# A change to a kernel

A Trainium2 kernel in raw Bass. Each change is traced through the code before it is run; then its result is given, and at the end why.

## The inputs

From the reference program:

~~~python
kernel_name = 'mk_gps_d2_gnn_r8_e82bf4'
~~~

The reference program's inputs, by name, type and shape:

~~~text
x: float32 [6250, 256]
src: int32 [106250]
dst: int32 [106250]
L0_gnn_W1: float32 [256, 256]
L0_gnn_b1: float32 [256]
L0_gnn_W2: float32 [256, 256]
L0_gnn_b2: float32 [256]
L0_mix_Wqkv: float32 [768, 256]
L0_mix_bqkv: float32 [768]
L0_mix_Wproj: float32 [256, 256]
L0_mix_bproj: float32 [256]
L0_mix_temperature: float32 [1, 8, 1, 1]
L0_ffn_router_w: float32 [32, 256]
L0_ffn_router_b: float32 [32]
L0_ffn_W1: float32 [32, 256, 64]
L0_ffn_b1: float32 [32, 64]
L0_ffn_W2: float32 [32, 64, 256]
L0_ffn_b2: float32 [32, 256]
L1_gnn_W: float32 [256, 256]
L1_gnn_a_src: float32 [8, 32]
L1_gnn_a_dst: float32 [8, 32]
L1_mix_W_qkv: float32 [256, 768]
L1_mix_b_qkv: float32 [768]
L1_mix_W_out: float32 [256, 256]
L1_mix_b_out: float32 [256]
L1_ffn_gate_w: float32 [256, 8]
L1_ffn_gate_b: float32 [8]
L1_ffn_W1: float32 [8, 256, 512]
L1_ffn_b1: float32 [8, 512]
L1_ffn_W2: float32 [8, 512, 256]
L1_ffn_b2: float32 [8, 256]
~~~

## The kernel

This version passes the check below. Parts that the changes do not touch are left out, as marked.

~~~python
from collections import namedtuple
from contextlib import ExitStack, contextmanager
import concourse.bass as bass
from concourse import mybir
F32 = mybir.dt.float32
BF16 = mybir.dt.bfloat16
I32 = mybir.dt.int32
U32 = mybir.dt.uint32
ALU = mybir.AluOpType
ACT = mybir.ActivationFunctionType
AX = mybir.AxisListType
P = 128
N = 6250
D = 256
T = 50
NP = T * P
# ... lines 17 to 27 left out
AW = GW + 4
# ... lines 29 to 31 left out
def cut(buf, at, *dims):
    whole = buf[tuple([slice(None)] * len(buf.shape))]
    return bass.AP(whole.tensor, whole.offset + at, [list(whole.ap[0]), *[list(d) for d in dims]])
def sub(ap, at, *dims):
    return bass.AP(ap.tensor, ap.offset + at, [list(ap.ap[0]), *[list(d) for d in dims]])
def flat(buf, at, *dims):
    whole = buf[tuple([slice(None)] * len(buf.shape))]
    return bass.AP(whole.tensor, whole.offset + at, [list(d) for d in dims])
def own(nc, name):
    return f"{name}_{nc.next_id()}"
def done(n):
    return n + 3
def landed(i, k=1):
    return 16 * k * (i + 2)
# ... lines 46 to 48 left out
def phase(nc, names, dma_names=()):
    with ExitStack() as held:
        sems = [held.enter_context(nc.semaphore(own(nc, n))) for n in (*names, *dma_names)]
        yield held, sems
        with nc.Block() as block:
            @block.gpsimd
            def _(pool):
                for s in sems:
                    pool.sem_clear(s)
# ... lines 58 to 85 left out
            def _(pool):
                pool.iota(iota_i[:, :], pattern=[[1, P]], base=0, channel_multiplier=0).then_inc(s_iota, 1)
                pool.iota(col_i[:, :], pattern=[[1, 1]], base=0, channel_multiplier=1).then_inc(s_iota, 1)
                pool.iota(node_i[:, :], pattern=[[P, T]], base=0, channel_multiplier=1).then_inc(s_iota, 1)
                pool.memset(pad_i[:, :], PAD_NODE).then_inc(s_pad, 1)
                pool.wait_ge(s_z, 1)
                for a in range(AGGS):
                    pool.dma_start(g.agg[a][NP:AROWS, :], cut(g.WS, 0, [1, GW])).then_inc(g.s_c[a], 16)
# ... lines 94 to 128 left out
        s_st, s_mv, s_turn, s_keep, s_sd, s_rs = sems
# ... lines 130 to 155 left out
            def _(act):
                act.wait_ge(s_keep, T // G)
                act.activation(SD[:, :], cut(g.mv, 1, [2, T]), ACT.Sqrt, bias=g.eps[:, 0:1]).then_inc(s_sd, 1)
# ... lines 159 to 166 left out
    _, packs = nc.values_load_multi_w_load_instructions(
        g.windows[0:1, bass.ds(i * (U // PACK), U // PACK)], engines=(engine,), min_val=0, max_val=T ** PACK - 1)
# ... lines 169 to 173 left out
        def sb(name, shape, dt=F32):
            return held.enter_context(nc.sbuf_tensor(own(nc, name), shape, dt))
# ... lines 176 to 178 left out
        self.S = sb("same_src", [P, 2, BATCH, P], BF16)
# ... lines 180 to 186 left out
        self.R = sb("rows", [P, BATCH, GW])
        self.pm = held.enter_context(nc.psum_tensor(own(nc, "pm"), [P, 512], F32))
        self.pr = held.enter_context(nc.psum_tensor(own(nc, "pr"), [P, 2, 512], F32))
        self.sems = [held.enter_context(nc.semaphore(own(nc, n))) for n in (
            "s_oh", "s_dup", "s_i1", "s_i2", "s_idx", "s_m", "s_mt", "s_r", "s_rc", "s_tr", "s_go", "s_low", "s_b0", "s_b1")]
# ... lines 192 to 195 left out
            def _(sp):
                for s in self.s_b:
                    sp.sem_inc(s, 16)
            @block.vector
            def _(dve):
                dve.sem_inc(self.s_oh, U)
                dve.sem_inc(self.s_dup, U)
                for s in (self.s_idx, self.s_i1, self.s_i2):
                    dve.sem_inc(s, 2)
                dve.tensor_scalar(out=self.TR[:, :], in0=g.pcol[:, :], scalar1=float(NP), scalar2=None,
                                  op0=ALU.add).then_inc(self.s_tr, 1)
                dve.wait_ge(self.s_tr, 1)
            @block.scalar
            def _(act):
                act.sem_inc(self.s_mt, U)
                act.sem_inc(self.s_rc, U)
            @block.gpsimd
            def _(pool):
                pool.sem_inc(self.s_go, U)
            @block.tensor
            def _(pe):
                pe.sem_inc(self.s_m, U)
                pe.sem_inc(self.s_r, U)
# ... lines 219 to 229 left out
        last = k0 + BATCH - 1
# ... lines 231 to 304 left out
            def _(pool):
                for s in self.g.s_c:
                    pool.wait_ge(s, 16 * (STEPS // AGGS + 1))
                for s in self.sems:
                    pool.sem_clear(s)
# ... lines 310 to 313 left out
    first, last = slot * 2 * U // slots, (slot + 1) * 2 * U // slots
# ... lines 315 to 341 left out
    with phase(nc, names, ["s_w", "s_kv0", "s_kv1", "s_qo0", "s_qo1"]) as (held, sems):
# ... lines 343 to 346 left out
        def sb(name, shape, dt=F32):
            return held.enter_context(nc.sbuf_tensor(own(nc, name), shape, dt))
        W = sb("w_qkv", [P, 2, 4 * D])
        B = sb("b_qkv", [P, 3 * D])
        RB = sb("res_bias", [P, 3, D])
        C = sb("ss_scale", [P, 2 * H])
        F = sb("norm_scale", [P, 2 * H])
        XS = sb("xs", [P, 2, D])
        XT = sb("xt", [P, 2, D])
        QKV = sb("qkv", [P, 2, 3 * D])
        SQ = sb("sq", [P, 2, 2 * D])
        SS = sb("ss", [P, 2, 2 * H])
# ... lines 359 to 362 left out
        QK = sb("qk", [P, 2, 2 * D])
        QT = sb("qt", [P, 2, D])
        px = held.enter_context(nc.psum_tensor(own(nc, "px"), [P, 2, D], F32))
        pq = held.enter_context(nc.psum_tensor(own(nc, "pq"), [P, 2, 1024], F32))
# ... lines 367 to 499 left out
                def squares(i, u):
                    n = i * 2 + u
                    act.wait_ge(s_qkv, done(n))
                    act.wait_ge(s_ss, done(n - 2))
                    act.activation(SQ[:, u, :], QKV[:, u, 0:2 * D], ACT.Square).then_inc(s_sq, 1)
# ... lines 505 to 617 left out
    with phase(nc, names, ["s_l0", "s_l1"]) as (held, sems):
        s_dup, s_z, s_acc, s_zero, s_out, s_tp, s_m, s_l0, s_l1 = sems
        s_l = (s_l0, s_l1)
        def sb(name, shape, dt=F32):
            return held.enter_context(nc.sbuf_tensor(own(nc, name), shape, dt))
# ... lines 623 to 630 left out
        KV = sb("kv_in", [P, 2, 2, P])
# ... lines 632 to 635 left out
        S = sb("sums", [P, ZW + HD + 1])
        SX = sb("sums_by_head", [P, PAIRS + 1, P])
        acc = held.enter_context(nc.psum_tensor(own(nc, "acc"), [P, 2, 512], F32))
# ... lines 639 to 686 left out
            def _(pool):
                with pool.Fori(0, ROUNDS0) as a:
                    for m in range(4):
                        graph.pool_half(pool, first_turn + a * 2 + m // 2, m % 2)
# ... lines 691 to 769 left out
    with phase(nc, names, ["s_w", "s_l0", "s_l1"]) as (held, sems):
        s_go, s_turn, s_z, s_zr, s_u, s_t, s_d, s_d2, s_rec, s_ot, s_pp, s_add, s_w, s_l0, s_l1 = sems
        s_l = (s_l0, s_l1)
        def sb(name, shape, dt=F32):
            return held.enter_context(nc.sbuf_tensor(own(nc, name), shape, dt))
# ... lines 775 to 778 left out
        R = sb("turned", [P, 2, len(TURNED), M])
# ... lines 780 to 783 left out
        py = held.enter_context(nc.psum_tensor(own(nc, "py"), [P, 2, 512], F32))
# ... lines 785 to 871 left out
            def _(act):
                with act.Fori(0, T // 2) as i:
                    graph.scalar_steps(act, i + FIRST, 0, U)
            @block.gpsimd
            def _(pool):
                with pool.Fori(0, T // 2) as i:
                    for h in (0, 1):
                        graph.pool_half(pool, i + FIRST, h)
# ... lines 880 to 927 left out
def steps_phase(nc, g):
    names = ["s_iota", "s_row", "s_bc", "s_sb", "s_k", "s_tk", "s_gf", "s_tp", "s_out", "s_fin", "s_pk", "s_rf", "s_ne", "s_pen",
             "s_bs", "s_mv", "s_sd", "s_rs", "s_nb", "s_xv", "s_xa"]
    with phase(nc, names, ["s_in", "s_st", "s_w", "s_pn"]) as (held, sems):
# ... lines 932 to 934 left out
        def sb(name, shape, dt=F32):
            return held.enter_context(nc.sbuf_tensor(own(nc, name), shape, dt))
# ... lines 937 to 963 left out
        with nc.Block() as block:
            @block.sync
            def _(sp):
# ... lines 967 to 975 left out
                for to, of in ((g.sfirst, cut(ed, 0, [2, SCOLS])), (g.slast, cut(ed, 1, [2, SCOLS])),
                               (g.srel, cut(rf, 0, [P, SCOLS]))):
                    sp.dma_start(flat(to, 0, [1, P], [P, SCOLS]), of,
                                 allow_slow_non_contiguous=True).then_inc(s_pn, 16)
# ... lines 980 to 1100 left out
def mean0_phase(nc, g, w):
    names = ["s_a", "s_b", "s_cnt", "s_rec", "s_mn", "s_tp", "s_mt", "s_mm", "s_add"]
    with phase(nc, names, ["s_w", "s_l0", "s_l1"]) as (held, sems):
        s_a, s_b, s_cnt, s_rec, s_mn, s_tp, s_mt, s_mm, s_add, s_w, s_l0, s_l1 = sems
        s_l = (s_l0, s_l1)
        def sb(name, shape, dt=F32):
            return held.enter_context(nc.sbuf_tensor(own(nc, name), shape, dt))
# ... lines 1108 to 1170 left out
            def _(act):
                act.sem_inc(s_mt, 2)
                with act.Fori(0, T // 2) as i:
                    for u in (0, 1):
                        n = i * 2 + u
                        act.wait_ge(s_tp, done(n))
                        act.wait_ge(s_mm, done(n - 2))
                        act.activation(MT[:, u, :], pt[:, u, 0:D], ACT.Copy).then_inc(s_mt, 1)
# ... lines 1179 to 1201 left out
def attend1_phase(nc, g):
    with phase(nc, ["s_cnt", "s_rec", "s_mn", "s_add"]) as (held, sems):
        s_cnt, s_rec, s_mn, s_add = sems
# ... lines 1205 to 1230 left out
def route_phase(nc, g, w, layer, cfg):
    names = ["s_go", "s_xs", "s_keep", "s_xtp", "s_xt", "s_lp", "s_lg", "s_mx", "s_ix", "s_ef", "s_oh", "s_e", "s_sub",
             "s_ex", "s_sum", "s_ri"]
    with phase(nc, names, ["s_w"]) as (held, sems):
        (s_go, s_xs, s_keep, s_xtp, s_xt, s_lp, s_lg, s_mx, s_ix, s_ef, s_oh, s_e, s_sub, s_ex, s_sum, s_ri,
         s_w) = sems
        def sb(name, shape, dt=F32):
            return held.enter_context(nc.sbuf_tensor(own(nc, name), shape, dt))
# ... lines 1239 to 1242 left out
        XS = sb("xs", [P, 2, D])
        XT = sb("xt", [P, 2, D])
# ... lines 1245 to 1254 left out
            def _(sp):
                sp.dma_start(WR[:, :, :], router_w.rearrange("(c p) o -> p c o", p=P)).then_inc(s_w, 16)
                sp.dma_start(BR[:, :], router_b.partition_broadcast(P)).then_inc(s_w, 16)
# ... lines 1258 to 1327 left out
            def _(pool):
                pool.sem_inc(s_keep, 2)
                with pool.Fori(0, T // 2) as i:
                    for u in (0, 1):
                        n = i * 2 + u
                        pool.wait_ge(s_xs, done(n))
                        pool.tensor_copy(cut(g.XN, n * (AW if layer else GW), [1, D]), XS[:, u, :]).then_inc(s_keep, 1)
                pool.wait_ge(s_keep, done(T - 1))
# ... lines 1336 to 1365 left out
    with phase(nc, names, ["s_zero"]) as (held, sems):
# ... lines 1367 to 1369 left out
        def sb(name, shape, dt=F32):
            return held.enter_context(nc.sbuf_tensor(own(nc, name), shape, dt))
# ... lines 1372 to 1374 left out
        up = sb("before", [P, P], BF16)
# ... lines 1376 to 1396 left out
            def _(sp):
                sp.wait_ge(s_z, 1)
                for k in range(0, STEPS_E, 4):
                    m = min(4, STEPS_E - k)
                    sp.dma_start(flat(g.xe, k * P * D, [m * D, P], [1, m * D]), g.zeros[:, 0:m * D]).then_inc(s_zero, 16)
                sp.wait_ge(s_zero, 16 * -(-STEPS_E // 4))
# ... lines 1403 to 1467 left out
            def _(pe):
                pe.wait_ge(s_cn, 1)
                for lhs, to in ((up, pw), (one, pc)):
                    for a in range(0, C, 512):
                        b = min(a + 512, C)
                        last = pe.matmul(to[:, a:b], lhs[:, :], g.choice[:, a:b], start=True, stop=True)
                    last.then_inc(s_pw, 1)
                pe.wait_ge(s_ek, 2)
                pe.matmul(pc[0:1, 0:P], EK[:, :], g.ident[:, :], start=True, stop=True).then_inc(s_er, 1)
def experts_phase(nc, g, w, layer, cfg):
    names = ["s_go", "s_xp", "s_xt", "s_h", "s_hb", "s_ha", "s_hp", "s_ht", "s_y", "s_yo"]
    with phase(nc, names, ["s_w", "s_l0", "s_l1", "s_o0", "s_o1"]) as (held, sems):
        s_go, s_xp, s_xt, s_h, s_hb, s_ha, s_hp, s_ht, s_y, s_yo, s_w, s_l0, s_l1, s_o0, s_o1 = sems
        s_l, s_o = (s_l0, s_l1), (s_o0, s_o1)
        def sb(name, shape, dt=F32):
            return held.enter_context(nc.sbuf_tensor(own(nc, name), shape, dt))
        NE, HID, TURNS = cfg.experts, cfg.hidden, cfg.steps // 2
        HC = max(1, HID // P)
        HR = min(HID, P)
# ... lines 1487 to 1492 left out
        XT = sb("xt", [P, 2, D])
        HB = sb("hb", [P, 2, HID])
        HA = sb("ha", [P, 2, HID])
        HT = sb("ht", [HR, 2, HC * P])
# ... lines 1497 to 1500 left out
        py = held.enter_context(nc.psum_tensor(own(nc, "py"), [P, 2, 512], F32))
        w1, b1, w2, b2 = ((w.L0_ffn_W1, w.L0_ffn_b1, w.L0_ffn_W2, w.L0_ffn_b2) if layer == 0 else
                          (w.L1_ffn_W1, w.L1_ffn_b1, w.L1_ffn_W2, w.L1_ffn_b2))
        NWT = 16 * (4 + HC)
        with nc.Block() as block:
            @block.sync
            def _(sp):
# ... lines 1508 to 1519 left out
                def load(i):
                    for u in (0, 1):
                        k = i * 2 + u
                        sp.wait_ge(s_xp, done(k - 2))
                        sp.dma_start(XI[:, u, :], flat(g.xe, k * P * D, [D, P], [1, D])).then_inc(s_l[u], 16)
# ... lines 1525 to 1527 left out
            def _(act):
# ... lines 1529 to 1537 left out
                def store(i):
                    for u in (0, 1):
                        k = i * 2 + u
                        act.wait_ge(s_yo, done(k))
                        act.dma_start(flat(g.ye, k * P * D, [D, P], [1, D]), YO[:, u, :]).then_inc(s_o[u], 16)
# ... lines 1543 to 1663 left out
def merge_phase(nc, g, layer, cfg, out):
    names = ["s_add", "s_st", "s_mv", "s_sd", "s_rs"]
    with phase(nc, names, ["s_out"]) as (held, sems):
        s_add, s_st, s_mv, s_sd, s_rs, s_out = sems
# ... lines 1668 to 1674 left out
        with nc.Block() as block:
            @block.gpsimd
            def _(pool):
                for q in range(J):
                    if q >= RING:
                        pool.wait_ge(s_add, q - RING + 1)
                    j = (q % cfg.top) * T + q // cfg.top
                    pool.indirect_dma_start(
                        out=Y[:, q % RING, :], out_offset=None, in_=flat(g.ye, 0, [D, cfg.steps * P], [1, D]),
                        in_offset=bass.IndirectOffsetOnAxis(ap=g.rowi[:, j:j + 1], axis=0)).then_inc(s_g[q % RING], 16)
# ... lines 1685 to 1715 left out
                def _(act):
                    act.wait_ge(s_mv, T)
                    act.activation(SD[:, :], cut(g.mv, 1, [2, T]), ACT.Sqrt, bias=g.eps[:, 0:1]).then_inc(s_sd, 1)
            if layer:
                @block.sync
                def _(sp):
                    stores = 0
                    for t in range(0, FULL, OUT_T):
                        m = min(OUT_T, FULL - t)
                        sp.wait_ge(s_add, cfg.top * (t + m))
                        sp.dma_start(out[t * P:(t + m) * P, :].rearrange("(t p) d -> p t d", p=P),
                                     g.X[:, t:t + m, :]).then_inc(s_out, 16)
                        stores += 1
                    sp.wait_ge(s_add, cfg.top * (FULL + 1))
                    sp.dma_start(out[FULL * P:N, :], g.X[0:REST, FULL, :]).then_inc(s_out, 16)
# ... lines 1731 to 1740 stand in the diff
        LAST = T // 2 - 1
        W = sb("w_project", [P, 2, D])
        AB = sb("a_src", [P, D])
        XS = sb("xs", [P, 2, D])
        XT = sb("xt", [P, 2, D])
# ... lines 1746 to 1748 left out
        pp = held.enter_context(nc.psum_tensor(own(nc, "pp"), [P, 2, 512], F32))
        with nc.Block() as block:
            @block.sync
            def _(sp):
                for s in s_t:
                    sp.sem_inc(s, 16)
                for s in s_p:
# ... lines 1756 to 1761 stand in the diff
                        sp.wait_ge(s_pj, done(n))
                        sp.wait_ge(s_red, done(n))
                        sp.dma_start(flat(g.xp, n * P * XW, [XW, P], [1, XW]), PJ[:, u, :]).then_inc(s_p[u], 16)
                def turned(i):
                    for u in (0, 1):
                        n = i * 2 + u
                        sp.wait_ge(s_xt, done(n))
                        sp.dma_start(flat(g.xT, n * P * D, [D, P], [1, D]), XT[:, u, :]).then_inc(s_t[u], 16)
                turned(0)
                with sp.Fori(0, LAST) as i:
# ... lines 1772 to 1777 stand in the diff
                    sp.wait_ge(s, landed(LAST))
            @block.vector
            def _(dve):
                for s in (s_xs, s_as, s_red):
# ... lines 1782 to 1784 left out
                last.then_inc(s_pre, 1)
                dve.wait_ge(s_w, 32)
                def normed(i):
# ... lines 1788 to 1793 stand in the diff
                def scores(i):
                    for u in (0, 1):
                        n = i * 2 + u
                        dve.wait_ge(s_pj, done(n))
                        dve.wait_ge(s_red, done(n - 2))
# ... lines 1799 to 1802 left out
                    for u in (0, 1):
                        n = i * 2 + u
                        dve.wait_ge(s_as, done(n))
                        dve.tensor_reduce(out=PJ[:, u, AW:XW], in_=PA[:, u, :].rearrange("p (h d) -> p h d", d=HD),
                                          axis=AX.X, op=ALU.add).then_inc(s_red, 1)
                normed(0)
                normed(1)
                with dve.Fori(1, LAST) as i:
                    normed(i + 1)
# ... lines 1812 to 1817 stand in the diff
                    act.sem_inc(s, 2)
                act.wait_ge(s_pre, 1)
                def turned(i):
                    for u in (0, 1):
                        n = i * 2 + u
                        act.wait_ge(s_xtp, done(n))
                        act.wait_ge(s_pp, done(n - 2))
# ... lines 1825 to 1840 left out
            def _(pe):
# ... lines 1842 to 1852 left out
                def projected(i):
                    for u in (0, 1):
                        n = i * 2 + u
                        pe.wait_ge(s_xt, done(n))
                        pe.wait_ge(s_pj, done(n - 2))
                        for c in (0, 1):
                            last = pe.matmul(pp[:, u, 0:D], XT[:, u, c * P:(c + 1) * P], W[:, c, :],
                                             start=c == 0, stop=c == 1)
                        last.then_inc(s_pp, 1)
                turned(0)
                with pe.Fori(0, LAST) as i:
# ... lines 1864 to 1890 stand in the diff
        S4 = sb("sum4", [P, 2, 1])
        A = sb("a", [P, 2, 2])
        R = sb("r", [P, 2, 2])
        RT = sb("root", [P, 2, 1])
        M = sb("m", [P, 2, 1])
        M2 = sb("m2", [P, 2, 1])
        IM = sb("im", [P, 2, 1])
# ... lines 1898 to 1960 stand in the diff
                dve.tensor_scalar(out=MB[:, :], in0=MB[:, :], scalar1=1.0 / D, scalar2=None,
                                  op0=ALU.mult).then_inc(s_c2, 1)
                dve.wait_ge(s_c2, 1)
                for c in (0, 1):
                    for k in (0, 1):
                        dve.tensor_scalar(out=W[:, c, k * D:(k + 1) * D], in0=W[:, c, k * D:(k + 1) * D],
                                          scalar1=MW[:, c, k:k + 1], scalar2=None, op0=ALU.subtract)
                for k in (0, 1):
                    last = dve.tensor_scalar(out=B[:, k * D:(k + 1) * D], in0=B[:, k * D:(k + 1) * D],
# ... lines 1970 to 1990 stand in the diff
                        dve.wait_ge(s_sk, done(n))
                        dve.tensor_scalar(out=A[:, u, :], in0=SS[:, u, :], scalar1=DIV_EPS, scalar2=None,
                                          op0=ALU.add).then_inc(s_a, 1)
                    for u in (0, 1):
                        n = i * 2 + u
                        dve.wait_ge(s_a, done(n))
                        dve.reciprocal(R[:, u, :], A[:, u, :]).then_inc(s_r, 1)
# ... lines 1998 to 2007 left out
                    for u in (0, 1):
                        n = i * 2 + u
                        dve.wait_ge(s_m2, done(n))
                        dve.reciprocal(IM[:, u, :], M2[:, u, :]).then_inc(s_im, 1)
                    for u in (0, 1):
                        n = i * 2 + u
                        dve.wait_ge(s_im, done(n))
                        dve.tensor_tensor(out=FA[:, u, 0:1], in0=R[:, u, 0:1], in1=IM[:, u, :], op=ALU.mult)
                        dve.tensor_tensor(out=FA[:, u, 1:2], in0=R[:, u, 1:2], in1=cut(g.valid, n, [1, 1]),
                                          op=ALU.mult).then_inc(s_fac, 1)
# ... lines 2018 to 2024 stand in the diff
                                                     scalar1=FA[:, u, k:k + 1], scalar2=None, op0=ALU.mult)
                        last.then_inc(s_n, 1)
                biased(0)
                with dve.Fori(0, HT - 1) as i:
# ... lines 2029 to 2036 stand in the diff
                dve.wait_ge(s_out, 3)
# ... lines 2038 to 2070 stand in the diff
                        act.wait_ge(s_sq, done(n))
                        act.activation(J4[:, u, :], SQ[:, u, 0:D], ACT.Square, accum_out=S4[:, u, :]).then_inc(s_s4, 1)
                    for u in (0, 1):
                        n = i * 2 + u
                        act.wait_ge(s_s4, done(n))
                        act.activation(RT[:, u, :], S4[:, u, :], ACT.Sqrt, bias=g.zero[:, 0:1]).then_inc(s_rt, 1)
# ... lines 2077 to 2120 stand in the diff
                        pe.wait_ge(s_n, done(n))
                        pe.wait_ge(s_qt, done(n - 2))
# ... lines 2123 to 2163 stand in the diff
ROUNDS = (TURNS - 1) // RINGS
assert ROUNDS * RINGS == TURNS - 1 and ROUNDS >= 2
def graph1_phase(nc, g):
    names = ["s_z", "s_cn", "s_ct", "s_ix", "s_go", "s_pr", "s_df", "s_oh", "s_pa", "s_acc", "s_st", "s_f", "s_b", "s_v", "s_ch",
             "s_sc", "s_cd", "s_m1", "s_cp", "s_pk", "s_ma", "s_mb", "s_arg", "s_ex", "s_wp", "s_wt", "s_fa", "s_fe",
             "s_dg", "s_fm", "s_rs", "s_er", "s_es"]
    with phase(nc, names, ["s_rows", "s_n0", "s_n1", "s_n2"]) as (held, sems):
        (s_z, s_cn, s_ct, s_ix, s_go, s_pr, s_df, s_oh, s_pa, s_acc, s_st, s_f, s_b, s_v, s_ch, s_sc, s_cd, s_m1, s_cp, s_pk, s_ma,
         s_mb, s_arg, s_ex, s_wp, s_wt, s_fa, s_fe, s_dg, s_fm, s_rs, s_er, s_es, s_rows, s_n0, s_n1, s_n2) = sems
        s_n = (s_n0, s_n1, s_n2)
        s_g = [pool_sems(nc, [f"s_g{b}{x}" for x in range(QUARTERS)]) for b in range(RINGS)]
        def sb(name, shape, dt=F32):
            return held.enter_context(nc.sbuf_tensor(own(nc, name), shape, dt))
# ... lines 2177 to 2187 left out
        MB = sb("max_all", [P, P])
# ... lines 2189 to 2205 left out
        QT = sb("break_after_turn", [H, U])
        SB = sb("state_before", [H, RINGS, U + 1])
        RB = sb("state_after", [H, U + 1])
# ... lines 2209 to 2224 left out
        with nc.Block() as block:
# ... lines 2226 to 2254 left out
            def _(dve):
# ... lines 2256 to 2351 left out
                def scale(i, packs):
# ... lines 2353 to 2355 left out
                    acc = cut(g.XN, at * AW, [HW1, H], [1, HW1])
# ... lines 2357 to 2521 left out
class Bag:
    pass
# ... lines 2524 to 2543 left out
def gnn_kernel(nc, x, src, dst, w, out):
# ... lines 2545 to 2547 left out
    g.kv = nc.dram_tensor("kv", [T, P, 2 * D], F32)
    g.qT = nc.dram_tensor("qT", [2, P, NP], F32)
    g.srows = nc.dram_tensor("srows", [SROWS, P], F32)
    g.wsteps = nc.dram_tensor("wsteps", [SROWS], I32)
    g.agg = [nc.dram_tensor(f"agg{a}", [AROWS, GW], F32) for a in range(AGGS)]
    ffn0, ffn1 = Bag(), Bag()
    ffn0.experts, ffn0.top, ffn0.hidden = 32, 1, 64
    ffn1.experts, ffn1.top, ffn1.hidden = 8, 2, 512
# ... lines 2556 to 2562 stand in the diff
    g.slast = nc.dram_tensor("step_last", [SROWS], F32)
    g.srel = nc.dram_tensor("step_first_rel", [SROWS], F32)
    g.xe = nc.dram_tensor("expert_in", [ffn1.steps * P, D], F32)
    g.ye = nc.dram_tensor("expert_out", [ffn1.steps * P, D], F32)
    with ExitStack() as held:
        def sb(name, shape, dt=F32):
            return held.enter_context(nc.sbuf_tensor(name, shape, dt))
        g.X = sb("X", [P, T, D])
        g.XN = sb("XN", [P, T * AW])
# ... lines 2572 to 2574 left out
        g.ident = sb("ident", [P, P])
# ... lines 2576 to 2580 left out
        g.ones = sb("ones", [P, P])
        g.zrow = sb("zrow", [1, 512])
# ... lines 2583 to 2595 left out
        with ExitStack() as mix0:
# ... lines 2597 to 2605 left out
            qkv0_phase(nc, g, w, graph)
            for q in (0, 1):
                keys0_phase(nc, g, graph, q)
# ... lines 2609 to 2616 stand in the diff
    import numpy as _np
    import concourse.bacc as _bacc
    from concourse import mybir as _mybir
# ... lines 2620 to 2622 left out
    def given(name, a):
        a = _np.ascontiguousarray(a)
        arrays[f"in_{name}_dram"] = a
        return nc.dram_tensor(f"in_{name}_dram", a.shape, _mybir.dt.from_np(a.dtype), kind="ExternalInput").ap()
# ... lines 2627 to 2642 left out
~~~

## The check

Each version is built for the chip and then run in the instruction-level simulator with its race detector on. The run must end, and the outputs must be finite and agree with the reference within bounds. A version can fail by a data race, a semaphore race, a deadlock, NaN or inf, wrong values, a read of memory that it has not written, or a refusal by the build. The simulator fills memory that was never written with NaN and refuses most reads of bytes that still belong to an earlier tile. The race detector takes semaphore waits and drains, with what follows from them, as order. Queue order serves between TensorE's matmuls and transposes, except in the row-tile case below; on another engine it does not order a compute instruction's write after an earlier compute instruction's read, whatever the distance. It also counts as data races, when nothing orders them, two engines on one PSUM bank and 32-partition quadrant, reads included; two matmuls from different row tiles of one tiling mode into one bank and quadrant; and two Pool instructions in which different Q7 cores both read or both write the same 16 partitions, the cores being counted from each operand's start partition. A wait on an engine's compute instruction covers its earlier compute instructions. Most reads of SBUF or PSUM bytes last written under another tensor's name are refused, padding included.

## Change 1, to the kernel above

~~~diff
--- before.py
+++ after.py
@@ -1731,10 +1731,22 @@
                     sp.wait_ge(s_out, 16 * (stores + 1))
 HW1 = HD + 1
 DIV_EPS, NORM_EPS = 1e-7, 1e-12
-def project1_phase(nc, g, w):
-    names = ["s_pre", "s_xs", "s_xtp", "s_xt", "s_pp", "s_pj", "s_as", "s_red"]
-    with phase(nc, names, ["s_w", "s_t0", "s_t1", "s_p0", "s_p1"]) as (held, sems):
-        s_pre, s_xs, s_xtp, s_xt, s_pp, s_pj, s_as, s_red, s_w, s_t0, s_t1, s_p0, s_p1 = sems
+def mix1_weights(nc, g, held):
+    def sb(name, shape):
+        return held.enter_context(nc.sbuf_tensor(own(nc, name), shape, F32))
+    m = Bag()
+    m.W = sb("w_qk_fold", [P, 2, 3 * D])
+    m.B = sb("b_qk", [P, 2 * D])
+    m.WVT = sb("w_v_t", [P, 2, D])
+    m.BV = sb("b_v", [P, 2])
+    m.BO = sb("b_out", [1, D])
+    m.WO = sb("w_out", [P, 2, D])
+    m.XS = sb("xs_kept", [P, T, D + 1])
+    return m
+def project1_phase(nc, g, w, mix):
+    names = ["s_pre", "s_xs", "s_xtp", "s_xt", "s_pp", "s_pj", "s_as", "s_red", "s_keep"]
+    with phase(nc, names, ["s_w", "s_mw", "s_t0", "s_t1", "s_p0", "s_p1"]) as (held, sems):
+        s_pre, s_xs, s_xtp, s_xt, s_pp, s_pj, s_as, s_red, s_keep, s_w, s_mw, s_t0, s_t1, s_p0, s_p1 = sems
         s_t, s_p = (s_t0, s_t1), (s_p0, s_p1)
         def sb(name, shape, dt=F32):
             return held.enter_context(nc.sbuf_tensor(own(nc, name), shape, dt))
@@ -1756,6 +1768,13 @@
                     sp.sem_inc(s, 16)
                 sp.dma_start(W[:, :, :], w.L1_gnn_W.rearrange("(c p) o -> p c o", p=P)).then_inc(s_w, 16)
                 sp.dma_start(AB[:, :], w.L1_gnn_a_src.rearrange("h d -> (h d)").partition_broadcast(P)).then_inc(s_w, 16)
+                sp.dma_start(mix.WVT[:, :, :], w.L1_mix_W_qkv_t[2 * D:3 * D, :].rearrange("(c p) o -> p c o", p=P)).then_inc(s_mw, 16)
+                sp.dma_start(mix.BV[:, :], w.L1_mix_b_qkv[2 * D:3 * D].rearrange("(c p) -> p c", p=P),
+                             allow_slow_non_contiguous=True).then_inc(s_mw, 16)
+                sp.dma_start(mix.BO[:, :], w.L1_mix_b_out.partition_broadcast(1)).then_inc(s_mw, 16)
+                sp.dma_start(mix.W[:, :, 0:2 * D], w.L1_mix_W_qkv[:, 0:2 * D].rearrange("(c p) o -> p c o", p=P)).then_inc(s_mw, 16)
+                sp.dma_start(mix.B[:, :], w.L1_mix_b_qkv[0:2 * D].partition_broadcast(P)).then_inc(s_mw, 16)
+                sp.dma_start(mix.WO[:, :, :], w.L1_mix_W_out.rearrange("(c p) o -> p c o", p=P)).then_inc(s_mw, 16)
                 def stored(i):
                     for u in (0, 1):
                         n = i * 2 + u
@@ -1772,6 +1791,7 @@
                     turned(i + 1)
                     stored(i)
                 stored(LAST)
+                sp.wait_ge(s_mw, 16 * 6)
                 for s in s_t:
                     sp.wait_ge(s, landed(LAST))
                 for s in s_p:
@@ -1788,6 +1808,7 @@
                     for u in (0, 1):
                         n = i * 2 + u
                         dve.wait_ge(s_xtp, done(n - 2))
+                        dve.wait_ge(s_keep, done(n - 2))
                         dve.tensor_scalar(out=XS[:, u, :], in0=cut(g.X, n * D, [1, D]), scalar1=cut(g.mv, n * 2, [1, 1]),
                                           scalar2=cut(g.mv, n * 2 + 1, [1, 1]), op0=ALU.subtract,
                                           op1=ALU.mult).then_inc(s_xs, 1)
@@ -1812,6 +1833,16 @@
                     scores(i - 1)
                 scores(LAST - 1)
                 scores(LAST)
+            @block.gpsimd
+            def _(pool):
+                pool.sem_inc(s_keep, 2)
+                pool.memset(mix.XS[:, :, D:D + 1], 1.0)
+                with pool.Fori(0, T // 2) as i:
+                    for u in (0, 1):
+                        n = i * 2 + u
+                        pool.wait_ge(s_xs, done(n))
+                        pool.tensor_copy(cut(mix.XS, n * (D + 1), [1, D]), XS[:, u, :]).then_inc(s_keep, 1)
+                pool.wait_ge(s_keep, done(T - 1))
             @block.scalar
             def _(act):
                 for s in (s_xt, s_pj):
@@ -1864,27 +1895,25 @@
                     turned(i + 1)
                     projected(i)
                 projected(LAST)
-def mix1_phase(nc, g, w):
-    names = ["s_fold", "s_root", "s_c1", "s_c2", "s_c3", "s_qkvp", "s_qkv", "s_sq", "s_sk", "s_s4", "s_a", "s_r", "s_rt", "s_m", "s_m2", "s_im",
-             "s_fac", "s_n", "s_ksq", "s_acc", "s_qtp", "s_qt", "s_zero", "s_out", "s_kt", "s_kw", "s_add", "s_pp"]
-    with phase(nc, names, ["s_w", "s_l0", "s_l1", "s_q0", "s_q1", "s_r0", "s_r1"]) as (held, sems):
-        (s_fold, s_root, s_c1, s_c2, s_c3, s_qkvp, s_qkv, s_sq, s_sk, s_s4, s_a, s_r, s_rt, s_m, s_m2, s_im, s_fac, s_n,
-         s_ksq, s_acc, s_qtp, s_qt, s_zero, s_out, s_kt, s_kw, s_add, s_pp, s_w, s_l0, s_l1, s_q0, s_q1, s_r0,
-         s_r1) = sems
-        s_l, s_q, s_rl = (s_l0, s_l1), (s_q0, s_q1), (s_r0, s_r1)
+def mix1_phase(nc, g, mix):
+    names = ["s_fold", "s_root", "s_c1", "s_c2", "s_c3", "s_rb", "s_res", "s_qkvp", "s_qk", "s_sq", "s_sk", "s_s4", "s_a", "s_r", "s_rt",
+             "s_m", "s_m2", "s_im", "s_fac", "s_n", "s_ksq", "s_ka", "s_acc", "s_qtp", "s_qt", "s_zero", "s_nrm", "s_out", "s_kt",
+             "s_kw", "s_add", "s_pp"]
+    with phase(nc, names, ["s_l0", "s_l1"]) as (held, sems):
+        (s_fold, s_root, s_c1, s_c2, s_c3, s_rb, s_res, s_qkvp, s_qk, s_sq, s_sk, s_s4, s_a, s_r, s_rt, s_m, s_m2, s_im, s_fac, s_n,
+         s_ksq, s_ka, s_acc, s_qtp, s_qt, s_zero, s_nrm, s_out, s_kt, s_kw, s_add, s_pp, s_l0, s_l1) = sems
+        s_l = (s_l0, s_l1)
         def sb(name, shape, dt=F32):
             return held.enter_context(nc.sbuf_tensor(own(nc, name), shape, dt))
-        W = sb("w_qkv", [P, 2, 4 * D])
-        B = sb("b_qkv", [P, 3 * D])
-        WVT = sb("w_v_t", [P, 2, D])
-        BV = sb("b_v", [P, 2])
-        BO = sb("b_out", [1, D])
+        W, B, WVT, BV, BO, WO = mix.W, mix.B, mix.WVT, mix.BV, mix.BO, mix.WO
+        X1 = D + 1
         RB = sb("res_bias", [1, D])
-        WO = sb("w_out", [P, 2, D])
+        RBB = sb("res_bias_all", [P, D])
+        BVW = sb("b_v_out", [1, D])
         MW = sb("mean_w", [P, 2, 2])
         MB = sb("mean_b", [P, 2])
         XT = sb("xt", [P, 2, D])
-        QKV = sb("qkv", [P, 2, 3 * D])
+        QK = sb("qk", [P, 2, 2 * D])
         SQ = sb("squares", [P, 2, 2 * D])
         J4 = sb("fourth", [P, 2, D])
         SS = sb("sums", [P, 2, 2])
@@ -1898,63 +1927,35 @@
         FA = sb("fac", [P, 2, 2])
         NQ = sb("norm", [P, 2, 2 * D])
         KSQ = sb("k_sq", [P, 2, D])
-        QT = sb("qt", [P, 2, D])
-        QL = sb("ql", [P, 2, D])
-        KV = sb("kv", [P, 2, D])
+        KA = sb("k_sq_sum", [P, D])
+        KV = sb("kx", [P, 2, X1])
         NR = sb("nr", [P, 2])
         NI = sb("ni", [P, 2])
-        KT = sb("kt", [P, 2, D])
-        KW = sb("kw", [P, 2, D])
+        KT, KW, KS = XT, J4, SQ[0:1, 0, 0:D]
         pq = held.enter_context(nc.psum_tensor(own(nc, "pq"), [P, 2, 1024], F32))
-        acc = held.enter_context(nc.psum_tensor(own(nc, "acc"), [P, 2, D], F32))
-        nrm = held.enter_context(nc.psum_tensor(own(nc, "nrm"), [P, 512], F32))
+        acc = held.enter_context(nc.psum_tensor(own(nc, "acc"), [P, 2, 512], F32))
         pr = held.enter_context(nc.psum_tensor(own(nc, "pr"), [P, 2, 512], F32))
         HT = T // 2
-        NWT = 16 * 6
+        AHEAD = 4
+        def out_of(n):
+            return (pr, acc)[n // 2 % 2][:, n % 2, 0:D]
         with nc.Block() as block:
             @block.sync
             def _(sp):
-                for s in (*s_l, *s_q, *s_rl):
+                for s in s_l:
                     sp.sem_inc(s, 16)
-                sp.dma_start(WVT[:, :, :], w.L1_mix_W_qkv_t[2 * D:3 * D, :].rearrange("(c p) o -> p c o", p=P)).then_inc(s_w, 16)
-                sp.dma_start(BV[:, :], w.L1_mix_b_qkv[2 * D:3 * D].rearrange("(c p) -> p c", p=P),
-                             allow_slow_non_contiguous=True).then_inc(s_w, 16)
-                sp.dma_start(BO[:, :], w.L1_mix_b_out.partition_broadcast(1)).then_inc(s_w, 16)
-                sp.dma_start(W[:, :, 0:3 * D], w.L1_mix_W_qkv.rearrange("(c p) o -> p c o", p=P)).then_inc(s_w, 16)
-                sp.dma_start(B[:, :], w.L1_mix_b_qkv.partition_broadcast(P)).then_inc(s_w, 16)
-                sp.dma_start(WO[:, :, :], w.L1_mix_W_out.rearrange("(c p) o -> p c o", p=P)).then_inc(s_w, 16)
-                def load(i):
+                with sp.Fori(0, HT) as i:
                     for u in (0, 1):
                         n = i * 2 + u
                         sp.wait_ge(s_qkvp, done(n - 2))
                         sp.dma_start(XT[:, u, :], flat(g.xT, n * P * D, [D, P], [1, D])).then_inc(s_l[u], 16)
-                def store(i):
-                    for u in (0, 1):
-                        n = i * 2 + u
-                        sp.wait_ge(s_qt, done(n))
-                        sp.dma_start(flat(g.q1, n * P * D, [D, P], [1, D]), QT[:, u, :]).then_inc(s_q[u], 16)
-                load(0)
-                load(1)
-                with sp.Fori(0, HT - 2) as i:
-                    load(i + 2)
-                    store(i)
-                store(HT - 2)
-                store(HT - 1)
-                for s in s_q:
-                    sp.wait_ge(s, landed(HT - 1))
-                with sp.Fori(0, HT) as i:
-                    for u in (0, 1):
-                        n = i * 2 + u
-                        sp.wait_ge(s_pp, done(n - 2))
-                        sp.dma_start(QL[:, u, :], flat(g.q1, n * P * D, [D, P], [1, D])).then_inc(s_rl[u], 16)
             @block.vector
             def _(dve):
-                for s in (s_root, s_qkv, s_a, s_r, s_m, s_m2, s_im, s_fac, s_n, s_add):
+                for s in (s_root, s_qk, s_a, s_r, s_m, s_m2, s_im, s_fac, s_n):
                     dve.sem_inc(s, 2)
-                dve.wait_ge(s_w, NWT)
                 dve.tensor_reduce(out=MW[:, :, :], in_=W[:, :, 0:2 * D].rearrange("p c (k d) -> p c k d", d=D),
                                   axis=AX.X, op=ALU.add)
-                dve.tensor_reduce(out=MB[:, :], in_=B[:, 0:2 * D].rearrange("p (k d) -> p k d", d=D), axis=AX.X,
+                dve.tensor_reduce(out=MB[:, :], in_=B[:, :].rearrange("p (k d) -> p k d", d=D), axis=AX.X,
                                   op=ALU.add).then_inc(s_c1, 1)
                 dve.wait_ge(s_c1, 1)
                 dve.tensor_scalar(out=MW[:, :, :], in0=MW[:, :, :], scalar1=1.0 / D, scalar2=None, op0=ALU.mult)
@@ -1970,21 +1971,22 @@
                                              scalar1=MB[:, k:k + 1], scalar2=None, op0=ALU.subtract)
                 last.then_inc(s_c3, 1)
                 dve.wait_ge(s_fold, 1)
-                dve.tensor_copy(W[:, :, 3 * D:4 * D], pr[:, :, 0:D])
-                dve.tensor_tensor(out=RB[:, :], in0=BO[:, :], in1=nrm[0:1, 0:D], op=ALU.add).then_inc(s_c3, 1)
+                dve.tensor_copy(W[:, :, 2 * D:3 * D], pr[:, :, 0:D])
+                dve.tensor_copy(BVW[:, :], acc[0:1, 0, 0:D])
+                dve.tensor_tensor(out=RB[:, :], in0=BO[:, :], in1=acc[0:1, 0, 0:D], op=ALU.add).then_inc(s_c3, 1)
                 dve.wait_ge(s_c3, 2)
                 def biased(i):
                     for u in (0, 1):
                         n = i * 2 + u
                         dve.wait_ge(s_qkvp, done(n))
-                        dve.wait_ge(s_acc, done(n - 2))
                         dve.wait_ge(s_sk, done(n - 2))
-                        dve.tensor_tensor(out=QKV[:, u, :], in0=pq[:, u, 0:3 * D], in1=B[:, :],
-                                          op=ALU.add).then_inc(s_qkv, 1)
+                        dve.tensor_tensor(out=QK[:, u, :], in0=pq[:, u, 0:2 * D], in1=B[:, :],
+                                          op=ALU.add).then_inc(s_qk, 1)
                     for u in (0, 1):
                         n = i * 2 + u
                         x = cut(g.X, n * D, [1, D])
-                        dve.tensor_tensor(out=x, in0=pq[:, u, 3 * D:4 * D], in1=x, op=ALU.add).then_inc(s_root, 1)
+                        dve.wait_ge(s_res, n + 1)
+                        dve.tensor_tensor(out=x, in0=pq[:, u, 2 * D:3 * D], in1=x, op=ALU.add).then_inc(s_root, 1)
                 def normed(i):
                     for u in (0, 1):
                         n = i * 2 + u
@@ -2018,7 +2020,7 @@
                     for u in (0, 1):
                         n = i * 2 + u
                         dve.wait_ge(s_fac, done(n))
-                        dve.wait_ge(s_qtp, done(n - 2))
+                        dve.wait_ge(s_acc, done(n - 2))
                         dve.wait_ge(s_ksq, done(n - 2))
                         for k in (0, 1):
                             last = dve.tensor_scalar(out=NQ[:, u, k * D:(k + 1) * D], in0=SQ[:, u, k * D:(k + 1) * D],
@@ -2029,8 +2031,8 @@
                     normed(i)
                     biased(i + 1)
                 normed(HT - 1)
-                dve.wait_ge(s_zero, 2)
-                dve.tensor_copy(NR[:, :], nrm[:, 0:2]).then_inc(s_out, 1)
+                dve.wait_ge(s_nrm, 1)
+                dve.tensor_copy(NR[:, :], pq[:, 0, 0:2]).then_inc(s_out, 1)
                 dve.wait_ge(s_out, 2)
                 dve.tensor_scalar(out=NI[:, :], in0=NR[:, :], scalar1=NORM_EPS, scalar2=None, op0=ALU.max
                                   ).then_inc(s_out, 1)
@@ -2038,33 +2040,33 @@
                 dve.reciprocal(NR[:, :], NI[:, :]).then_inc(s_out, 1)
                 dve.wait_ge(s_out, 4)
                 for c in (0, 1):
-                    last = dve.tensor_scalar(out=KV[:, c, :], in0=acc[:, c, :], scalar1=NR[:, c:c + 1], scalar2=None,
+                    last = dve.tensor_scalar(out=KV[:, c, :], in0=acc[:, c, 0:X1], scalar1=NR[:, c:c + 1], scalar2=None,
                                              op0=ALU.mult)
                 last.then_inc(s_kt, 1)
                 dve.wait_ge(s_kt, 2)
-                dve.tensor_copy(KT[:, :, :], pr[:, :, 0:D]).then_inc(s_kt, 1)
+                dve.tensor_copy(KT[:, :, :], pr[:, :, 0:D])
+                dve.tensor_copy(KS, pq[0:1, 1, 0:D]).then_inc(s_kt, 1)
                 dve.wait_ge(s_kw, 1)
                 dve.tensor_scalar(out=KW[:, :, :], in0=pq[:, 0:2, 0:D], scalar1=float(N) ** -0.5, scalar2=None,
                                   op0=ALU.mult).then_inc(s_kw, 1)
                 dve.wait_ge(s_root, done(T - 1))
-                with dve.Fori(0, HT) as i:
-                    for u in (0, 1):
-                        n = i * 2 + u
-                        dve.wait_ge(s_pp, done(n))
-                        dve.tensor_tensor(out=cut(g.X, n * D, [1, D]), in0=pr[:, u, 0:D],
-                                          in1=cut(g.X, n * D, [1, D]), op=ALU.add).then_inc(s_add, 1)
-                dve.wait_ge(s_add, done(T - 1))
+                for n in range(T):
+                    dve.wait_ge(s_pp, n + 1)
+                    dve.tensor_tensor(out=g.X[:, n, :], in0=out_of(n), in1=g.X[:, n, :], op=ALU.add).then_inc(s_add, 1)
+                dve.wait_ge(s_add, T)
             @block.scalar
             def _(act):
                 for s in (s_sq, s_sk, s_s4, s_rt, s_ksq, s_qt):
                     act.sem_inc(s, 2)
+                act.wait_ge(s_fold, 2)
+                act.activation(RBB[:, :], pr[:, 0, 0:D], ACT.Copy).then_inc(s_rb, 1)
                 with act.Fori(0, HT) as i:
                     for u in (0, 1):
                         n = i * 2 + u
-                        act.wait_ge(s_qkv, done(n))
+                        act.wait_ge(s_qk, done(n))
                         act.wait_ge(s_n, done(n - 2))
-                        act.activation(SQ[:, u, 0:D], QKV[:, u, 0:D], ACT.Square, accum_out=SS[:, u, 0:1]).then_inc(s_sq, 1)
-                        act.activation(SQ[:, u, D:2 * D], QKV[:, u, D:2 * D], ACT.Square,
+                        act.activation(SQ[:, u, 0:D], QK[:, u, 0:D], ACT.Square, accum_out=SS[:, u, 0:1]).then_inc(s_sq, 1)
+                        act.activation(SQ[:, u, D:2 * D], QK[:, u, D:2 * D], ACT.Square,
                                        accum_out=SS[:, u, 1:2]).then_inc(s_sk, 1)
                     for u in (0, 1):
                         n = i * 2 + u
@@ -2077,44 +2079,62 @@
                     for u in (0, 1):
                         n = i * 2 + u
                         act.wait_ge(s_n, done(n))
-                        act.wait_ge(s_acc, done(n - 2))
+                        act.wait_ge(s_ka, done(n - 2))
                         act.activation(KSQ[:, u, :], NQ[:, u, D:2 * D], ACT.Square).then_inc(s_ksq, 1)
                     for u in (0, 1):
                         n = i * 2 + u
                         act.wait_ge(s_qtp, done(n))
-                        act.wait_ge(s_q[u], landed(i - 1))
-                        act.activation(QT[:, u, :], pr[:, u, 0:D], ACT.Copy).then_inc(s_qt, 1)
-                act.wait_ge(s_zero, 2)
+                        act.activation(cut(g.XN, n * D, [1, D]), pr[:, u, 0:D], ACT.Copy).then_inc(s_qt, 1)
                 act.wait_ge(s_out, 1)
                 act.activation(NR[:, :], NR[:, :], ACT.Sqrt, bias=g.zero[:, 0:1]).then_inc(s_out, 1)
+            @block.gpsimd
+            def _(pool):
+                pool.sem_inc(s_ka, 1)
+                pool.memset(KA[:, :], 0.0).then_inc(s_ka, 1)
+                pool.wait_ge(s_rb, 1)
+                def residual(n):
+                    pool.tensor_tensor(out=cut(g.X, n * D, [1, D]), in0=cut(g.X, n * D, [1, D]), in1=RBB[:, :],
+                                       op=ALU.add).then_inc(s_res, 1)
+                def squares(n, u):
+                    pool.wait_ge(s_ksq, done(n))
+                    pool.wait_ge(s_ka, done(n - 1))
+                    pool.tensor_tensor(out=KA[:, :], in0=KSQ[:, u, :], in1=KA[:, :], op=ALU.add).then_inc(s_ka, 1)
+                for n in range(AHEAD):
+                    residual(n)
+                with pool.Fori(0, (T - AHEAD) // 2) as i:
+                    for u in (0, 1):
+                        residual(i * 2 + u + AHEAD)
+                        squares(i * 2 + u, u)
+                for n in range(T - AHEAD, T):
+                    squares(n, n % 2)
             @block.tensor
             def _(pe):
-                for s in (s_qkvp, s_acc, s_qtp, s_pp):
+                for s in (s_qkvp, s_acc, s_qtp):
                     pe.sem_inc(s, 2)
                 def zero(start, stop):
-                    pe.matmul(acc[:, :, :], g.zrow[0:1, 0:P], g.zrow[0:1, :], start=start, stop=stop)
-                    pe.matmul(nrm[:, :], g.zrow[0:1, 0:P], g.zrow[0:1, :], start=start, stop=stop).then_inc(s_zero, 1)
-                pe.wait_ge(s_w, NWT)
+                    for b in (0, 1):
+                        last = pe.matmul(acc[:, b, :], g.zrow[0:1, 0:P], g.zrow[0:1, :], start=start, stop=stop)
+                    last.then_inc(s_zero, 1)
                 for m in (0, 1):
                     for c in (0, 1):
                         pe.matmul(pr[:, m, 0:D], WVT[:, c, m * P:(m + 1) * P], WO[:, c, :], start=c == 0, stop=c == 1)
                 for c in (0, 1):
-                    last = pe.matmul(nrm[0:1, 0:D], BV[:, c:c + 1], WO[:, c, :], start=c == 0, stop=c == 1)
+                    last = pe.matmul(acc[0:1, 0, 0:D], BV[:, c:c + 1], WO[:, c, :], start=c == 0, stop=c == 1)
                 last.then_inc(s_fold, 1)
                 pe.wait_ge(s_c3, 2)
+                pe.matmul(pr[:, 0, 0:D], g.ones[0:1, 0:P], RB[0:1, :], start=True, stop=True).then_inc(s_fold, 1)
                 zero(True, False)
                 def products(i):
                     for u in (0, 1):
                         n = i * 2 + u
                         pe.wait_ge(s_l[u], landed(i))
-                        pe.wait_ge(s_qkv, done(n - 2))
+                        pe.wait_ge(s_qk, done(n - 2))
                         pe.wait_ge(s_root, done(n - 2))
                         for c in (0, 1):
-                            for a, b in ((0, 512), (512, 1024)):
-                                pe.matmul(pq[:, u, a:b], XT[:, u, c * P:(c + 1) * P], W[:, c, a:b],
-                                          start=c == 0, stop=c == 1 and a == 0)
-                        pe.matmul(pq[:, u, 3 * D:4 * D], g.ones[0:1, 0:P], RB[0:1, :], start=False,
-                                  stop=True).then_inc(s_qkvp, 1)
+                            for a, b in ((0, 512), (512, 768)):
+                                last = pe.matmul(pq[:, u, a:b], XT[:, u, c * P:(c + 1) * P], W[:, c, a:b],
+                                                 start=c == 0, stop=c == 1)
+                        last.then_inc(s_qkvp, 1)
                 def sums(i):
                     for u in (0, 1):
                         n = i * 2 + u
@@ -2123,41 +2143,41 @@
                         for c in (0, 1):
                             last = pe.transpose(pr[:, u, c * P:(c + 1) * P], NQ[:, u, c * P:(c + 1) * P], g.ident[:, :])
                         last.then_inc(s_qtp, 1)
-                        pe.wait_ge(s_ksq, done(n))
                         for c in (0, 1):
-                            pe.matmul(acc[:, c, :], NQ[:, u, D + c * P:D + (c + 1) * P], QKV[:, u, 2 * D:3 * D],
-                                      start=False, stop=False)
-                        for c in (0, 1):
-                            last = pe.matmul(nrm[:, c:c + 1], KSQ[:, u, c * P:(c + 1) * P], g.ones[:, 0:1],
-                                             start=False, stop=False)
+                            last = pe.matmul(acc[:, c, 0:X1], NQ[:, u, D + c * P:D + (c + 1) * P],
+                                             cut(mix.XS, n * X1, [1, X1]), start=False, stop=False)
                         last.then_inc(s_acc, 1)
                 products(0)
+                pe.wait_ge(s_rb, 1)
                 with pe.Fori(0, HT - 1) as i:
                     products(i + 1)
                     sums(i)
                 sums(HT - 1)
                 zero(False, True)
+                pe.wait_ge(s_ka, done(T - 1))
+                for c in (0, 1):
+                    last = pe.matmul(pq[:, 0, c:c + 1], KA[:, c * P:(c + 1) * P], g.ones[:, 0:1], start=True, stop=True)
+                last.then_inc(s_nrm, 1)
                 pe.wait_ge(s_kt, 1)
                 pe.wait_ge(s_qt, done(T - 1))
                 for c in (0, 1):
                     for d in (0, 1):
-                        last = pe.transpose(pr[:, d, c * P:(c + 1) * P], KV[:, c, d * P:(d + 1) * P], g.ident[:, :])
+                        pe.transpose(pr[:, d, c * P:(c + 1) * P], KV[:, c, d * P:(d + 1) * P], g.ident[:, :])
+                    last = pe.matmul(pq[0:1, 1, c * P:(c + 1) * P], KV[:, c, D:X1], g.ident[:, :], start=True, stop=True)
                 last.then_inc(s_kt, 1)
                 pe.wait_ge(s_kt, 3)
                 for c in (0, 1):
                     for d in (0, 1):
-                        last = pe.matmul(pq[:, c, 0:D], KT[:, d, c * P:(c + 1) * P], WO[:, d, :], start=d == 0, stop=d == 1)
+                        pe.matmul(pq[:, c, 0:D], KT[:, d, c * P:(c + 1) * P], W[:, d, 2 * D:3 * D], start=d == 0, stop=False)
+                    last = pe.matmul(pq[:, c, 0:D], SQ[0:1, 0, c * P:(c + 1) * P], BVW[0:1, :], start=False, stop=True)
                 last.then_inc(s_kw, 1)
                 pe.wait_ge(s_kw, 2)
-                with pe.Fori(0, HT) as i:
-                    for u in (0, 1):
-                        n = i * 2 + u
-                        pe.wait_ge(s_rl[u], landed(i))
-                        pe.wait_ge(s_add, done(n - 2))
-                        for c in (0, 1):
-                            last = pe.matmul(pr[:, u, 0:D], QL[:, u, c * P:(c + 1) * P], KW[:, c, :],
-                                             start=c == 0, stop=c == 1)
-                        last.then_inc(s_pp, 1)
+                for n in range(T):
+                    if n >= 4:
+                        pe.wait_ge(s_add, n - 3)
+                    for c in (0, 1):
+                        last = pe.matmul(out_of(n), cut(g.XN, n * D + c * P, [1, P]), KW[:, c, :], start=c == 0, stop=c == 1)
+                    last.then_inc(s_pp, 1)
 QUARTERS = 4
 QB = U // QUARTERS
 RINGS = 3
@@ -2556,7 +2576,6 @@
     for f in (ffn0, ffn1):
         f.steps = -(-(f.top * T + f.experts - 1) // 2) * 2
     g.xT = nc.dram_tensor("xn1_t", [NP * D], F32)
-    g.q1 = nc.dram_tensor("q1_t", [NP * D], F32)
     g.xp = nc.dram_tensor("projected", [NP * XW], F32)
     g.pen = nc.dram_tensor("penalty", [SROWS, 3 * P], F32)
     g.sfirst = nc.dram_tensor("step_first", [SROWS], F32)
@@ -2609,8 +2628,10 @@
             queries0_phase(nc, g, graph, w)
             graph.end(nc)
         feed_forward(nc, g, w, 0, ffn0, out)
-        project1_phase(nc, g, w)
-        mix1_phase(nc, g, w)
+        with ExitStack() as mixing:
+            mix = mix1_weights(nc, g, mixing)
+            project1_phase(nc, g, w, mix)
+            mix1_phase(nc, g, mix)
         graph1_phase(nc, g)
         feed_forward(nc, g, w, 1, ffn1, out)
 def kernel(**inputs):
~~~

### Trace

1. Hunks in order.
- `mix1_weights`: new held SBUF tensors `W`, `B`, `WVT`, `BV`, `BO`, `WO`, and `XS` [P, 50, 257].
- `project1_phase`: six loads on `s_mw`, a Pool block that copies `XS` into `mix.XS`, semaphore `s_keep`.
- `mix1_phase` head: new names; `KT, KW, KS` alias `XT`, `J4`, `SQ`; PSUM becomes `pq` 4 banks, `acc` 2, `pr` 2.
- sync: only the `XT` loads remain; `g.q1` traffic goes.
- vector: V leaves `QK`; `s_res` guards X; the tail is unrolled over `out_of(n)`.
- scalar: `RBB` is made; transposed q goes to `g.XN`.
- Pool: residual bias and `KA` sums.
- tensor: 768-column products, 257-column sums, new tail.
- `gnn_kernel`: `q1` removed, `mixing` stack added.

2. Do the names unpack in order? In `project1_phase`, `s_keep` ends the first list, then `s_w, s_mw, s_t0, ...`, matching. In `mix1_phase` the 32 names match the tuple through `s_pp`, then `s_l0, s_l1`. Aligned.

3. Are the weights in place before mix1, whose `s_w` waits are gone? Six DMAs give 96, and `sp.wait_ge(s_mw, 16 * 6)` stands before SP leaves its block. The full count of 16 per DMA is needed, as the Trainium skill's DMA page states, and the total of six can only be met by all six. `W[:, :, 2D:3D]` is not loaded; `tensor_copy(W[:, :, 2 * D:3 * D], pr...)` fills it before `s_c3` reaches 2, which PE awaits.

4. The Pool copy in project1. Start `s_keep`=2; tile 0 waits `s_xs` 3. DVE for n=0, 1, 2 waits `s_keep` 1, 2, 3; tile 2 thus needs copy 0. Last: 52 = `done(49)`. `XS` slot reuse is guarded on both readers. The ones column is memset ahead on Pool and covered by the final wait. All 257 columns of 50 tiles are written.

5. PSUM set-up. PE fills `pr` and `acc[0:1, 0, 0:D]`, `s_fold`=1. DVE reads both, `s_c3`=2. PE then writes `pr[:, 0]`, `s_fold`=2, ACT reads it into `RBB`, `s_rb`=1. Could `sums(0)` transpose into `pr` under that read? `pe.wait_ge(s_rb, 1)` precedes the loop. `zero(True, False)` rewrites `acc` only after `s_c3` 2, so BVW and RB have been read. Each DVE instruction here has one PSUM input.

6. Products. Per u, columns 0:512 and 512:768 occupy two different banks, each started at c=0, so neither `start` clears the other's bits. Reuse waits `s_qk` and `s_root` for n-2, covering DVE's reads of both banks. `acc[:, c, 0:257]` fits one bank per c, and the zeroing matmuls set all 512 columns' bits before `start=False`.

7. Could the Pool order deadlock with DVE? Residuals 0 to 3 go first, then residual(4), squares(0), residual(5), squares(1). `biased(2)` needs residual(5), which follows squares(0), which needs `s_ksq` of tile 0 from `normed(0)`, issued earlier on DVE. Middle, `biased(12)`: residual(25) follows squares(20), from `normed(10)`. Last: residual(49) follows squares(44), from `normed(22)`; `biased(24)` is issued after `normed(23)`. The loop makes 23 trips, residuals 4..49 and squares 0..45; the tail does 46..49 with slot n%2. No cycle.

8. `KA` counting. sem_inc 1 and memset give 2; squares(0) waits `done(-1)`=2, leaves 3; squares(49) leaves 52, which PE awaits. ACT's `KSQ` rewrite waits n+1: tile 2 waits 3, so squares(0). Each Pool read of `KA` waits on its own predecessor, which the GPSIMD page of the Trainium skill asks for across cores. All operands start at partition 0 in SBUF, legal for GpSimd.

9. Guards removed. `normed` now waits `s_acc` of n-2 in place of `s_qtp`; the acc matmuls come after the transposes on PE, so both reads of `NQ` are covered. `QK` no longer feeds PE; `s_sk` covers ACT's two reads. `s_zero` is incremented and never awaited; the readers of `acc` use `s_nrm`, incremented by a PE matmul after the closing zero.

10. Tail. PE writes `pq[:, 0, 0:2]` after `sums(24)`, whose `s_n` wait implies DVE finished reading tile 48's bank. The two one-column groups both start, but neither accumulates later. `s_out` goes 1 (DVE), 2 (ACT), 3, 4. `KV` takes 257 columns; `s_kt` 1. PE waits `s_qt` for all tiles, so ACT is off `pr`. The `pq[0:1, 1, ...]` row is K=128, M=1, N=128, legal.

11. Aliases. `KT` over `XT`: every load was awaited by PE, and `s_kt` 2 follows the products. `KS` over `SQ`: DVE's own reads of `SQ` need more than queue order; `s_n` to PE to `s_kt` 2 back to DVE supplies it, and ACT's reads reach DVE through `s_s4` and `s_rt`. `KW` over `J4`: the same ACT chain orders the writes, and nothing reads `J4`. `KS` is read by PE after `s_kt` 3.

12. Algebra. (K^T xs)(Wv Wo) + (K^T 1)(bv Wo): `KT` against `W[:, d, 2D:3D]`, then `SQ[0:1, 0, ...]` against `BVW` with `start=False`, in one bank per c. The `NR` scaling reaches the sum column because it sits in `KV`. K rows of padding are zeroed by `g.valid`. X gains `RB` through Pool and the folded product through DVE, as earlier the matmul gave both.

13. Final loop. `out_of` cycles four banks: n=0 `pr`0, 1 `pr`1, 2 `acc`0, 3 `acc`1. n=4 waits `s_add` 1, n=49 waits 46, the reader of n-4. `s_add` and `s_pp` have no initial increments, and DVE waits n+1. `acc` was last read for `KV`, before `s_kt` 1. DVE waits `s_root` 52 before touching X again.

14. `g.XN` as q store: offsets to 50·256, inside 50·AW. Was anything live in it? Layer 0's route already left stride-GW data there. Its initialisation in `graph1_phase` is left out, so this point is not decided by printed lines, though XN was dirty before too.

15. Space. X is 51,200 bytes; XN is 200·AW, somewhat over 51,200; `mix` takes 51,400 + 13,320 = 64,720; mix1's own tensors come to about 24,700. That is roughly 195,000 with XN near 53,000, before the other globals, against about 212,992. The globals are left out, so the total cannot be formed; the aliases show the room is small.

16. No printed line yields a race, stall or wrong value. The riskiest access is the write of `KS` over `SQ`, closed by `dve.wait_ge(s_kt, 2)`. The remaining doubt is SBUF room, which would be a refusal by the build. The forecast is a pass.

Verdict before the run: it passes the check (chance of passing: 77 in 100).

### Result

The version passed the check. It also gave the right result on a Trainium2 chip.

## Why change 1 passed

A near version failed with a data race:

~~~text
RaceCondition: Single-core race (core 0)
READ(k_sq_sum_16495) without proper synchronization with prior op WRITE(k_sq_sum_16495) which is Pool instruction #1169, but this READ is only synchronized with Pool instructions through #1165.
Prior Instruction I-16923 :  PL TensorTensor wait:S[s_ka_16462]>=R[Pool_tmp_16920] out=[dt.float32@k_sq_sum_16495_set:[[256, 128], [1, 256]]] in=[dt.float32@k_sq_16494_set:[[512, 128], [1, 256]], dt.float32@k_sq_sum_16495_set:[[256, 128], [1, 256]]] op=AluOpType.add  update:S[s_ka_16462]++1
[cut]
~~~

From that version to this one:

~~~diff
--- before.py
+++ after.py
@@ -2090,5 +2090,5 @@
             @block.gpsimd
             def _(pool):
-                pool.sem_inc(s_ka, 2)
+                pool.sem_inc(s_ka, 1)
                 pool.memset(KA[:, :], 0.0).then_inc(s_ka, 1)
                 pool.wait_ge(s_rb, 1)
@@ -2155,5 +2155,5 @@
                 sums(HT - 1)
                 zero(False, True)
-                pe.wait_ge(s_ka, done(T))
+                pe.wait_ge(s_ka, done(T - 1))
                 for c in (0, 1):
                     last = pe.matmul(pq[:, 0, c:c + 1], KA[:, c * P:(c + 1) * P], g.ones[:, 0:1], start=True, stop=True)
~~~

The easiest place to break was the running sum in `KA`: each Pool `tensor_tensor` reads and rewrites what the previous one wrote, and only `pool.wait_ge(s_ka, done(n - 1))` orders them.

In this version `pool.sem_inc(s_ka, 1)` and the memset give 2. Add n waits for n + 2, and `s_ka` reaches that only once the memset and adds 0 to n - 1 have finished. The last add leaves 52, which `pe.wait_ge(s_ka, done(T - 1))` awaits.

The near version began with `sem_inc(s_ka, 2)`, so the memset gave 3. Add 0's wait of 2 then no longer covered the memset (its `s_ksq` wait still did, through DVE's `s_res` waits), and add n was sure only of add n - 2. The message shows this: a read of `k_sq_sum_16495` lacks order with the write by I-16923, Pool #1169, being synchronised only through #1165. The cut message does not name the reader; it is a Pool add, as only those and PE read `KA`. PE is ruled out, since its wait `done(T)` = 53 matched 3 + 50.

That a Pool read after a Pool write needs this wait comes from the message. The GPSIMD page asks it only where another core wrote; all these operands start at partition 0.

In the near version `act.wait_ge(s_ka, done(n - 2))` was short too: tile 2's wait of 3 was met by the memset alone, so `KSQ` could be rewritten before add 0 read it (the message does not report this).

The trace in hindsight. Step 8 decided it: 2 before the first add, 3 after it, 52 after the last, with each add waiting on its predecessor and ACT's wait for tile 2 meeting add 0. Recounted, these hold.

Step 16 ranked `KS` over `SQ` as the riskiest access; the near run shows the `KA` count to be at least as fragile.

Step 14 (`AW` and what is live in `XN`) and step 15 (the globals) rested on left-out lines; the pass settles that the build had room and that reusing `XN` met the check. Step 11's `s_rt` wait on DVE is also not printed, but `pe.wait_ge(s_qt, done(T - 1))` before `s_kt` 2 closes the ACT order in print.

To carry over. When a Pool running sum is guarded by a counter, add up the initial increments and the memset's own, and check that add n's wait can be met only after add n - 1; one extra initial increment makes every such wait one add short.
